# A change to a kernel

A Trainium2 kernel in raw Bass for eight cores. Each change is traced through the code before it is run; then its result is given, and at the end why.

## The inputs

From the reference program:

~~~python
kernel_name = 'mk_macaron_d1_jaxref_1024_54a90f'
def setup_inputs(seed: int = 0):
    np.random.seed(seed)
    _w = jnp.asarray
    def _L0_attn_setup():
        import jax, jax.numpy as jnp
        import numpy as np
        D_IN = 1024
        D_ATT = 1024
        D_OUT = 1024
        N, S = (8, 4096)
        key = jax.random.key(seed)
        ks = jax.random.split(key, 5)
        sc_in = 1.0 / np.sqrt(D_IN)
        sc_att = 1.0 / np.sqrt(D_ATT)
        return {'x': jax.random.normal(ks[0], (N, S, D_IN), dtype=jnp.float32), 'Wq': jax.random.normal(ks[1], (D_IN, D_ATT), dtype=jnp.float32) * sc_in, 'bq': jnp.zeros((D_ATT,), dtype=jnp.float32), 'Wk': jax.random.normal(ks[2], (D_IN, D_ATT), dtype=jnp.float32) * sc_in, 'bk': jnp.zeros((D_ATT,), dtype=jnp.float32), 'Wv': jax.random.normal(ks[3], (D_IN, D_ATT), dtype=jnp.float32) * sc_in, 'bv': jnp.zeros((D_ATT,), dtype=jnp.float32), 'Wo': jax.random.normal(ks[4], (D_ATT, D_OUT), dtype=jnp.float32) * sc_att, 'bo': jnp.zeros((D_OUT,), dtype=jnp.float32)}
    _L0_attn_in = _L0_attn_setup()
    def _L0_ffn_setup():
        import jax, jax.numpy as jnp
        import numpy as np
        D_MODEL = 1024
        key = jax.random.key(seed)
        k_x, k_w, k_a1, k_a2 = jax.random.split(key, 4)
        x = jax.random.normal(k_x, (4, 2048, D_MODEL), dtype=jnp.float32)
        weight = jax.random.normal(k_w, (D_MODEL, D_MODEL), dtype=jnp.float32) * 0.02
        aux_weight1 = jax.random.normal(k_a1, (D_MODEL, D_MODEL), dtype=jnp.float32) * 0.02
        aux_weight2 = jax.random.normal(k_a2, (D_MODEL, D_MODEL), dtype=jnp.float32) * 0.02
        bias = jnp.zeros((D_MODEL,), dtype=jnp.float32)
        return {'x': x, 'weight': weight, 'aux_weight1': aux_weight1, 'aux_weight2': aux_weight2, 'bias': bias}
    _L0_ffn_in = _L0_ffn_setup()
    _d = {
        "L0_attn_x": _L0_attn_in["x"],
        "L0_attn_Wq": _L0_attn_in["Wq"],
        "L0_attn_bq": _L0_attn_in["bq"],
        "L0_attn_Wk": _L0_attn_in["Wk"],
        "L0_attn_bk": _L0_attn_in["bk"],
        "L0_attn_Wv": _L0_attn_in["Wv"],
        "L0_attn_bv": _L0_attn_in["bv"],
        "L0_attn_Wo": _L0_attn_in["Wo"],
        "L0_attn_bo": _L0_attn_in["bo"],
        "L0_ffn_weight": _L0_ffn_in["weight"],
        "L0_ffn_aux_weight1": _L0_ffn_in["aux_weight1"],
        "L0_ffn_aux_weight2": _L0_ffn_in["aux_weight2"],
        "L0_ffn_bias": _L0_ffn_in["bias"],
    }
    _x0 = _d["L0_attn_x"]
    _d["L0_attn_x"] = jax.random.normal(jax.random.fold_in(jax.random.key(seed), 1), (32, 2048, 1024), dtype=_x0.dtype)
    del _x0
    return _d
~~~

## The kernel

This version passes the check below. Parts that the changes do not touch are left out, as marked.

~~~python
import numpy as np
import concourse.bass as bass
import concourse.mybir as mybir
from concourse.bass_utils import run_bass_kernel_spmd
F32 = mybir.dt.float32
BF16 = mybir.dt.bfloat16
AF = mybir.ActivationFunctionType
ALU = mybir.AluOpType
AX = mybir.AxisListType
NCORES = 8
SEQ_PER_CORE = 4
S_LEN = 2048
D = 1024
TILE = 512
NT = SEQ_PER_CORE * S_LEN // TILE
NB = 4 * NT
TPS = S_LEN // TILE
NCH = D // 128
NPE = 6
KLATE = 8 * NT - 8
def build_program():
    nc = bass.Bass("TRN2", target_bir_lowering=False)
    x_d = nc.dram_tensor("x", [SEQ_PER_CORE * S_LEN, D], F32, kind="ExternalInput").ap()
    wt_d = nc.dram_tensor("Wt", [D, D], F32, kind="ExternalInput").ap()
    a1_d = nc.dram_tensor("A1", [D, D], F32, kind="ExternalInput").ap()
    a2_d = nc.dram_tensor("A2", [D, D], F32, kind="ExternalInput").ap()
    wq_d = nc.dram_tensor("Wq", [D, D], F32, kind="ExternalInput").ap()
    wk_d = nc.dram_tensor("Wk", [D, D], F32, kind="ExternalInput").ap()
    wv_d = nc.dram_tensor("Wv", [D, D], F32, kind="ExternalInput").ap()
    wo_d = nc.dram_tensor("Wo", [D, D], F32, kind="ExternalInput").ap()
    bcol_d = {n: nc.dram_tensor(n, [128, NCH], F32, kind="ExternalInput").ap() for n in ("bq", "bk", "bv")}
    brow_d = {n: nc.dram_tensor(n, [D], F32, kind="ExternalInput").ap() for n in ("bo", "bfn")}
    ibf_d = nc.dram_tensor("Ibf", [128, 128], BF16, kind="ExternalInput").ap()
    out_d = nc.dram_tensor("out", [SEQ_PER_CORE * S_LEN, D], F32, kind="ExternalOutput").ap()
    y1sp = nc.dram_tensor("y1sp", [NT, 128, 4 * D], F32, kind="Internal").ap()
    u2sp = nc.dram_tensor("u2sp", [NT, 128, 4 * D], BF16, kind="Internal").ap()
    def sb(name, cols, dt=F32):
        return nc.alloc_sbuf_tensor(name, [128, cols], dt).ap()
    Mb = sb("Mb", NCH * D, BF16)
    W1 = sb("W1", NCH * D, BF16)
    W2 = sb("W2", NCH * D, BF16)
    W3 = sb("W3", NCH * D, BF16)
    XR = [sb(f"xr{i}", 4 * D) for i in range(3)]
    BF, BO = sb("BF", D), sb("BO", D)
    Tr = [sb(f"tr{i}", D) for i in range(4)]
    U = [sb(f"u{i}", D, BF16) for i in range(4)]
    UF = [sb(f"uf{i}", D, BF16) for i in range(4)]
    U2F = [sb(f"u2f{i}", 4 * D, BF16) for i in range(2)]
    ER = [sb(f"er{i}", TILE) for i in range(4)]
    RR = [sb(f"rr{i}", TILE) for i in range(4)]
    W4 = sb("W4", NCH * D, BF16)
    ibf = sb("ibf", 128, BF16)
    bcol = {n: sb(n + "_s", NCH) for n in ("bq", "bk", "bv")}
# ... lines 54 to 58 left out
    rs = {n: [sb(f"rs{n}_{i}", 3) for i in range(4)] for n in (1, 2)}
# ... lines 60 to 64 left out
    PP = [nc.alloc_psum_tensor(f"pp{i}", [128, D], F32).ap() for i in range(4)]
    HB = [PP[i // 2][:, 512 * (i % 2): 512 * (i % 2) + 512] for i in range(8)]
    psT = [HB[6 + i].bitcast(BF16) for i in range(2)]
    sem = nc.alloc_semaphore
    s_ibf, s_bcol, s_bf, s_bo = sem("s_ibf"), sem("s_bcol"), sem("s_bf"), sem("s_bo")
    s_w1 = [[sem(f"s_w1_{h}_{c}") for c in range(NCH)] for h in range(3)]
    s_a2 = [sem(f"s_a2_{c}") for c in range(NCH)]
    s_wk, s_wv, s_wq, s_wo = sem("s_wk"), sem("s_wv"), sem("s_wq"), sem("s_wo")
    s_x = [sem(f"s_x{i}") for i in range(3)]
# ... lines 74 to 80 left out
    s_u2t = [sem(f"s_u2t{i}") for i in range(4)]
    s_u3t = [sem(f"s_u3t{i}") for i in range(4)]
    p_pt, p_m, p_t1, p_f1, p_k, p_v = (sem(n) for n in ("p_pt", "p_m", "p_t1", "p_f1", "p_k", "p_v"))
    p_q, p_o, p_f2, p_last = (sem(n) for n in ("p_q", "p_o", "p_f2", "p_last"))
    a_nb = sem("a_nb")
    a_pt, a_m, a_t1, a_th1, a_n2, a_kr = (sem(n) for n in ("a_pt", "a_m", "a_t1", "a_th1", "a_n2", "a_kr"))
    a_q, a_ln, a_w, a_g, a_th2 = (sem(n) for n in ("a_q", "a_ln", "a_w", "a_g", "a_th2"))
    v_pt, v_m = sem("v_pt"), sem("v_m")
    v_const, v_s1, v_n1, v_b1, v_y1, v_s2, v_kv, v_sum = (
        sem(n) for n in ("v_const", "v_s1", "v_n1", "v_b1", "v_y1", "v_s2", "v_kv", "v_sum"))
    v_qf, v_V, v_bo, v_y2, v_s3, v_bf, v_out, v_last = (
        sem(n) for n in ("v_qf", "v_V", "v_bo", "v_y2", "v_s3", "v_bf", "v_out", "v_last"))
    g_r1, g_r2, g_n3 = sem("g_r1"), sem("g_r2"), sem("g_n3")
    def yslot(k):
        return (k + 1) % 3
    OPAIR = [PP[3], PP[2], PP[1], PP[3]]
    def qbank(k, c):
        return HB[(0, 1, 6, 7)[c % 4] if k == 0 else (1, 4, 6, 2, 4, 7, 1, 6)[c]]
# ... lines 99 to 106 left out
    def U1BUF(b):
        return U[b] if b < 4 else U[b % 2]
    def F1PAIR(b):
        return PP[(1, 2, 0)[b % 3]] if b < NPE else PP[3 - 3 * (b % 2)]
    def turned1(b):
        return 16 * ((b - NPE) // 4 + 1)
    def kbank(c):
        return PP[1 + c % 2][:, 0:512]
    def vbank(c):
        return PP[1 + c % 2][:, 512:1024]
    def sync_program(s):
        s.dma_start(out=ibf, in_=ibf_d).then_inc(s_ibf, 16)
        for n in ("bq", "bk", "bv"):
            s.dma_start(out=bcol[n], in_=bcol_d[n]).then_inc(s_bcol, 16)
        def load_x(k):
            s.dma_start(out=XR[k % 3].rearrange("p (sb d) -> p sb d", d=D),
                        in_=x_d[k * TILE:(k + 1) * TILE, :].rearrange("(sb p) d -> p sb d", p=128),
                        ).then_inc(s_x[k % 3], 16)
        for c in range(NCH):
            s.wait_ge(s_w1[2][c], 16)
        load_x(0)
        s.dma_start(out=BF, in_=brow_d["bfn"].partition_broadcast(128)).then_inc(s_bf, 16)
        for c in range(NCH):
            s.wait_ge(s_a2[c], 16)
        load_x(1)
        s.wait_ge(s_wv, 16)
        load_x(2)
        s.dma_start(out=BO, in_=brow_d["bo"].partition_broadcast(128)).then_inc(s_bo, 16)
        for k in range(NT):
            s.wait_ge(v_y1, 4 * (k + 1))
            s.dma_start(out=y1sp[k], in_=XR[k % 3]).then_inc(s_y1st[k % 3], 16)
            if k == NT - 1:
                s.wait_ge(s_u2st[0], 16)
                for i in range(2):
                    s.dma_start(out=Q0F[i], in_=u2sp[0][:, 2 * D * i: 2 * D * i + 2 * D]).then_inc(s_q0f, 16)
            for q in range(4):
                s.wait_ge(s_u2t[q], 16 * (k + 1))
            s.dma_start(out=u2sp[k], in_=U2F[k % 2]).then_inc(s_u2st[k % 2], 16)
            if k + 3 < NT:
                s.wait_ge(s_y1st[k % 3], 16 * (k // 3 + 1))
                s.wait_ge(a_n2, 4 * (k + 1))
                load_x(k + 3)
        def load_y1(k):
            s.dma_start(out=XR[yslot(k)], in_=y1sp[k]).then_inc(s_y1ld[yslot(k)], 16)
        def load_u2(k):
            s.dma_start(out=U2F[k % 2], in_=u2sp[k]).then_inc(s_u2ld[k % 2], 16)
        for i in range(3):
            s.wait_ge(s_y1st[i], 16 * ((NT + 2 - i) // 3))
        for i in range(2):
            s.wait_ge(s_u2st[i], 16 * (NT // 2))
        s.wait_ge(a_n2, NB)
        load_y1(0)
        load_y1(1)
        s.wait_ge(p_v, 8 * NT)
# ... lines 161 to 187 left out
    def gpsimd_program(g):
        def load_chunk(dst, src, c, done, lo=0, hi=D):
            g.dma_start(out=dst[:, D * c + lo: D * c + hi], in_=src[128 * c: 128 * c + 128, lo:hi]).then_inc(done, 16)
        def load(dst, src, done):
            g.dma_start(out=dst.rearrange("p (c d) -> p c d", d=D),
                        in_=src.rearrange("(c p) d -> p c d", p=128)).then_inc(done, 16)
        for c in range(NCH):
            load_chunk(W2, a1_d, c, s_w1[0][c], 0, 512)
            load_chunk(W1, wt_d, c, s_w1[0][c], 0, 512)
        for c in range(NCH):
            load_chunk(W2, a1_d, c, s_w1[1][c], 512, D)
        for c in range(NCH):
            load_chunk(W1, wt_d, c, s_w1[2][c], 512, D)
        for c in range(NCH):
            load_chunk(W3, a2_d, c, s_a2[c])
        g.wait_ge(v_const, 1)
        def rstd_ln1(b):
            r = rs[1][b % 4]
            g.wait_ge(v_s1, b + 1)
            if b >= 4:
                g.wait_ge(v_n1, b - 3)
            g.tensor_tensor(out=r[:, 1:2], in0=r[:, 0:1], in1=c_mhalf, op=ALU.pow).then_inc(g_r1, 1)
        def rstd_ln2(b):
            r = rs[2][b % 4]
            g.wait_ge(v_s2, b + 1)
            if b >= 4:
                g.wait_ge(a_n2, b - 3)
            g.tensor_tensor(out=r[:, 1:2], in0=r[:, 0:1], in1=c_mhalf, op=ALU.pow).then_inc(g_r2, 1)
        for b in range(4):
            rstd_ln1(b)
        g.wait_ge(p_pt, 16)
        g.wait_ge(s_x[1], 16)
        load(W1, wk_d, s_wk)
        load(W2, wv_d, s_wv)
        rstd_ln1(4)
        rstd_ln1(5)
        for b in range(4):
            rstd_ln2(b)
        rstd_ln1(6)
        rstd_ln2(4)
        rstd_ln1(7)
        rstd_ln2(5)
        rstd_ln1(8)
        g.wait_ge(p_m, 8)
        for j in range(NB):
            if j + 9 < NB:
                rstd_ln1(j + 9)
            if j + 6 < NB:
                rstd_ln2(j + 6)
            if 8 <= j < 8 + NCH:
                load_chunk(W3, wq_d, j - 8, s_wq)
            elif 8 + NCH <= j < 8 + 2 * NCH:
                load_chunk(W4, wo_d, j - 8 - NCH, s_wo)
        def norm3(b):
            m, r = mv[2][b % 4], rs[2][b % 4]
            g.wait_ge(v_s3, b + 1)
            g.tensor_scalar(out=r[:, 0:1], in0=m[:, 1:2], scalar1=1e-5, scalar2=None, op0=ALU.add)
            g.tensor_scalar(out=r[:, 2:3], in0=m[:, 0:1], scalar1=-1.0, scalar2=None, op0=ALU.mult)
            g.drain()
            g.tensor_tensor(out=r[:, 1:2], in0=r[:, 0:1], in1=c_mhalf, op=ALU.pow)
            g.drain()
            if b >= 4:
                g.wait_ge(s_u3t[b % 4], 16 * (b // 4))
            g.tensor_scalar(out=U[b % 4], in0=XR[yslot(b // 4)][:, D * (b % 4): D * (b % 4) + D], scalar1=r[:, 2:3],
                            scalar2=r[:, 1:2], op0=ALU.add, op1=ALU.mult).then_inc(g_n3, 1)
        g.wait_ge(a_n2, NB)
        for q in range(4):
            g.wait_ge(s_u1t[q], turned1(NB - 4 + q))
            g.wait_ge(s_u2t[q], 16 * (NB // 4))
        for b in range(NB):
            norm3(b)
    def tensor_program(t):
        def p_matmuls(mlo, h, loaded, count):
            for c in range(NCH):
                if loaded is not None:
                    t.wait_ge(loaded[c], count)
                for m in range(mlo, mlo + 4):
                    if h == 1 and c == 0:
                        if m % 2 == 0:
                            t.wait_ge(a_pt, m // 2 + 1)
                        else:
                            t.wait_ge(v_pt, m // 2 + 1)
                    ins = t.matmul(out=HB[m], lhsT=W2[:, D * c + 128 * m: D * c + 128 * m + 128],
                                   rhs=W1[:, D * c + 512 * h: D * c + 512 * h + 512],
                                   start=(c == 0), stop=(c == NCH - 1))
                    if c == NCH - 1:
                        ins.then_inc(p_pt, 1)
        p_matmuls(0, 0, s_w1[0], 32)
        p_matmuls(4, 0, s_w1[1], 16)
        p_matmuls(0, 1, s_w1[2], 16)
        p_matmuls(4, 1, None, 0)
        def m_matmul(m, h, c, bank):
            return t.matmul(out=bank, lhsT=W4[:, D * c + 128 * m: D * c + 128 * m + 128],
                            rhs=W3[:, D * c + 512 * h: D * c + 512 * h + 512],
                            start=(c == 0), stop=(c == NCH - 1))
        for c in range(NCH):
            t.wait_ge(s_a2[c], 16)
            for m in range(4):
                if c == 0:
                    t.wait_ge(a_pt, 5 + m)
                    t.wait_ge(v_pt, 5 + m)
                for h in range(2):
                    ins = m_matmul(m, h, c, HB[2 * m + h])
                if c == NCH - 1:
                    ins.then_inc(p_m, 1)
        def chunk_matmul(bank, w, c, fm):
            for d in range(NCH):
                ins = t.matmul(out=bank, lhsT=w[:, D * d + 128 * c: D * d + 128 * c + 128],
                               rhs=fm[:, TILE * d: TILE * d + TILE], start=(d == 0), stop=(d == NCH - 1))
            return ins
        def ffn1(b):
            if b >= NPE + 2:
                t.wait_ge(v_b1, b - 1)
            elif b == NPE + 1:
                t.wait_ge(v_b1, NPE)
            elif b == NPE:
                t.wait_ge(a_t1, NPE)
            elif b >= 3:
                t.wait_ge(v_b1, b - 2)
            if b < NPE:
                t.wait_ge(a_t1, b + 1)
            else:
                t.wait_ge(s_u1t[b % 4], turned1(b))
            for h in range(2):
                for c in range(NCH):
                    if b == 0 and h == 0 and c == 0:
                        t.wait_ge(v_m, 4)
                    if b == 0 and h == 0:
                        t.wait_ge(a_m, max(c + 1, 6))
                    ins = t.matmul(out=F1PAIR(b)[:, 512 * h: 512 * h + 512],
                                   lhsT=UF[b % 4][:, 128 * c: 128 * c + 128],
                                   rhs=Mb[:, D * c + 512 * h: D * c + 512 * h + 512],
                                   start=(c == 0), stop=(c == NCH - 1))
            ins.then_inc(p_f1, 1)
        def k_chunk(k, c):
            if c == 0:
                for q in range(4):
                    t.wait_ge(s_u2t[q], 16 * (k + 1))
            n = 8 * k + c
            if n >= 2:
                t.wait_ge(a_kr, n - 1)
            else:
                t.wait_ge(v_b1, 4 + n)
            chunk_matmul(kbank(c), W1, c, U2F[k % 2]).then_inc(p_k, 1)
        def v_chunk(k, c):
            n = 8 * k + c
            if n >= 2:
                t.wait_ge(v_kv, n - 1)
            chunk_matmul(vbank(c), W2, c, U2F[k % 2]).then_inc(p_v, 1)
        def m_rows(m):
            if m == 7:
                t.wait_ge(a_m, 5)
            else:
                t.wait_ge(a_m, m - 3)
                t.wait_ge(v_m, m - 3)
            for h in range(2):
                for c in range(NCH):
                    ins = m_matmul(m, h, c, PP[(m - 4) % 3][:, 512 * h: 512 * h + 512])
            ins.then_inc(p_m, 1)
        def u1_transpose(b):
            if b == 0:
                t.wait_ge(s_ibf, 16)
                t.wait_ge(a_m, 4)
            elif b == 1:
                t.wait_ge(v_m, 4)
            else:
                t.wait_ge(a_t1, b - 1)
            t.wait_ge(v_n1, b + 1)
            for c in range(NCH):
                ins = t.transpose(out=psT[b % 2][:, 128 * c: 128 * c + 128], in_=U1BUF(b)[:, 128 * c: 128 * c + 128],
                                  identity=ibf)
            ins.then_inc(p_t1, 1)
        m_rows(4)
        m_rows(5)
        u1_transpose(0)
        m_rows(6)
# ... lines 364 to 369 left out
        u1_transpose(4)
        ffn1(2)
        u1_transpose(5)
        for b in range(3, NPE):
            ffn1(b)
        def q_chunk(k, c):
            if c == 0:
                if k == 0:
# ... lines 378 to 462 left out
        for j in range(NB - 4):
            k, q = j // 4, j % 4
            k_chunk(k, 2 * q)
            if j == 0:
                t.wait_ge(s_wv, 16)
            v_chunk(k, 2 * q)
            if j + 6 < NB:
                ffn1(j + 6)
            k_chunk(k, 2 * q + 1)
            v_chunk(k, 2 * q + 1)
# ... lines 473 to 501 left out
        for q in range(4):
            ffn2(NT - 1, q)
    def scalar_program(a):
        for h in range(2):
            for m in range(0, NCH, 2):
                a.wait_ge(p_pt, 8 * h + m + 1)
                a.activation(out=W4[:, D * m + 512 * h: D * m + 512 * h + 512], in_=HB[m],
                             func=AF.Copy).then_inc(a_pt, 1)
        def u1_turn(b):
            a.wait_ge(v_n1, b + 1)
            a.wait_ge(p_f1, b - 3)
            a.dma_start(out=UF[b % 4].rearrange("p (c t) -> p c t", t=128), in_=U1BUF(b),
                        transpose=True).then_inc(s_u1t[b % 4], 16)
# ... lines 515 to 517 left out
        def m_out(m):
            a.wait_ge(p_m, m + 1)
            a.activation(out=Mb[:, D * m: D * m + D], in_=PP[(m - 4) % 3], func=AF.Copy).then_inc(a_m, 1)
        def u1_out(b):
            a.wait_ge(p_t1, b + 1)
            if b >= 4:
                a.wait_ge(p_f1, b - 3)
            a.activation(out=UF[b % 4], in_=psT[b % 2], func=AF.Copy).then_inc(a_t1, 1)
        def tanh1(b):
            a.wait_ge(v_b1, b + 1)
            a.activation(out=Tr[b % 4], in_=Tr[b % 4], func=AF.Tanh).then_inc(a_th1, 1)
        def norm2(b):
            a.wait_ge(g_r2, b + 1)
            if b >= 2:
                a.wait_ge(s_u2t[(b - 2) % 4], 16 * ((b - 2) // 4 + 1))
            else:
                a.wait_ge(p_t1, b + 3)
            a.activation(out=nb[b % 4], in_=rs[2][b % 4][:, 2:3], func=AF.Copy,
                         scale=rs[2][b % 4][:, 1:2]).then_inc(a_nb, 1)
            a.wait_ge(a_nb, b + 1)
            a.activation(out=U[2 + b % 2], in_=XR[(b // 4) % 3][:, D * (b % 4): D * (b % 4) + D], func=AF.Identity,
                         bias=nb[b % 4], scale=rs[2][b % 4][:, 1:2]).then_inc(a_n2, 1)
        def u2_turn(b):
            k = b // 4
            a.wait_ge(a_n2, b + 1)
            if k >= 2 and b % 4 == 0:
                a.wait_ge(p_v, 8 * (k - 1))
                a.wait_ge(s_u2st[k % 2], 16 * (k // 2))
            fm = U2F[k % 2].rearrange("p (c t) -> p c t", t=TILE)
            a.dma_start(out=fm[:, :, 128 * (b % 4): 128 * (b % 4) + 128], in_=U[2 + b % 2],
                        transpose=True).then_inc(s_u2t[b % 4], 16)
        def k_out(k, c):
            n = 8 * k + c
            a.wait_ge(p_k, n + 1)
            if n >= KLATE:
                a.wait_ge(v_kv, n - 1)
            elif n >= 4:
                a.wait_ge(v_kv, n - 3)
            a.activation(out=ER[kslot(n)], in_=kbank(c), func=AF.Exp, bias=bcol["bk"][:, c:c + 1], scale=1.0)
            a.activation(out=RR[kslot(n)], in_=kbank(c), func=AF.Relu, bias=bcol["bk"][:, c:c + 1],
                         scale=1.0).then_inc(a_kr, 1)
# ... lines 559 to 567 left out
        u1_out(4)
        tanh1(1)
        u1_out(5)
        norm2(0)
        u2_turn(0)
        tanh1(2)
        norm2(1)
        u2_turn(1)
        tanh1(3)
        norm2(2)
        u2_turn(2)
        norm2(3)
        u2_turn(3)
        tanh1(4)
        u1_turn(6)
        tanh1(5)
        u1_turn(7)
        norm2(4)
        u2_turn(4)
        def q_out(k, c):
            n = 8 * k + c
            a.wait_ge(p_q, n + 1)
            if k == 0:
                if c < 2:
                    a.wait_ge(v_kv, KLATE)
                else:
                    a.wait_ge(v_V, c - 1)
            else:
                a.wait_ge(v_kv, 8 * NT)
                a.wait_ge(v_V, n - 3)
            a.activation(out=ER[qslot(n)], in_=qbank(k, c), func=AF.Exp, bias=bcol["bq"][:, c:c + 1], scale=1.0)
            a.activation(out=RR[qslot(n)], in_=qbank(k, c), func=AF.Relu, bias=bcol["bq"][:, c:c + 1],
                         scale=1.0).then_inc(a_q, 1)
# ... lines 601 to 618 left out
        def u3_turn(b):
            a.wait_ge(g_n3, b + 1)
            a.wait_ge(p_f1, NB)
            if b >= 4:
                a.wait_ge(p_f2, b - 3)
            a.dma_start(out=UF[b % 4].rearrange("p (c t) -> p c t", t=128), in_=U[b % 4],
                        transpose=True).then_inc(s_u3t[b % 4], 16)
        a.wait_ge(s_bcol, 48)
        for j in range(NB - 4):
            k, q = j // 4, j % 4
            k_out(k, 2 * q)
            if j + 8 < NB:
                u1_turn(j + 8)
            if j + 5 < NB:
                norm2(j + 5)
            if j + 6 < NB:
                tanh1(j + 6)
            k_out(k, 2 * q + 1)
            if j + 5 < NB:
                u2_turn(j + 5)
        a.wait_ge(v_sum, 1)
        q_out(0, 0)
        k_out(NT - 1, 0)
# ... lines 642 to 720 left out
        for h in range(2):
            a.wait_ge(v_bf, NB + h)
            a.activation(out=Tf[3][:, 512 * h: 512 * h + 512], in_=Tf[3][:, 512 * h: 512 * h + 512],
                         func=AF.Tanh).then_inc(a_th2, 1)
    def vector_program(v):
        v.memset(c_mhalf, -0.5)
        v.memset(c_eps6, 1e-6).then_inc(v_const, 1)
        for h in range(2):
            for m in range(1, NCH, 2):
                v.wait_ge(p_pt, 8 * h + m + 1)
                v.tensor_copy(out=W4[:, D * m + 512 * h: D * m + 512 * h + 512], in_=HB[m]).then_inc(v_pt, 1)
        def moments(rows, w, m):
            v.bn_stats(out=w[:, 0:6], in_=rows[:, 0:512])
            v.bn_stats(out=w[:, 6:12], in_=rows[:, 512:1024])
            v.drain()
            return v.bn_aggr(out=m, in_=w)
        def xrows(b):
            return XR[(b // 4) % 3][:, D * (b % 4): D * (b % 4) + D]
        def yrows(b):
            return XR[yslot(b // 4)][:, D * (b % 4): D * (b % 4) + D]
        def stats1(b):
            if b % 4 == 0:
                v.wait_ge(s_x[(b // 4) % 3], 16 * (b // 12 + 1))
            v.wait_ge(v_s1, b)
            moments(xrows(b), bst[0], mv[1][b % 4])
            v.drain()
            v.tensor_scalar(out=rs[1][b % 4][:, 0:1], in0=mv[1][b % 4][:, 1:2], scalar1=1e-5, scalar2=None,
                            op0=ALU.add).then_inc(v_s1, 1)
        def norm1(b):
            v.wait_ge(g_r1, b + 1)
            if b >= NPE + 2:
                v.wait_ge(s_u1t[(b - 2) % 4], turned1(b - 2))
            elif b >= 6:
                v.wait_ge(p_t1, b - 1)
            elif b >= 4:
                v.wait_ge(p_t1, b - 3)
            v.tensor_scalar(out=U1BUF(b), in0=xrows(b), scalar1=mv[1][b % 4][:, 0:1], scalar2=rs[1][b % 4][:, 1:2],
                            op0=ALU.subtract, op1=ALU.mult).then_inc(v_n1, 1)
        def bias1(b):
            v.wait_ge(p_f1, b + 1)
            v.tensor_tensor(out=Tr[b % 4], in0=F1PAIR(b), in1=BF, op=ALU.add).then_inc(v_b1, 1)
        def resid1(b):
            v.wait_ge(a_th1, b + 1)
            v.scalar_tensor_tensor(out=xrows(b), in0=Tr[b % 4], scalar=0.5, in1=xrows(b),
                                   op0=ALU.mult, op1=ALU.add).then_inc(v_y1, 1)
        def stats2(b):
            if b >= 4:
                v.wait_ge(a_n2, b - 3)
            v.wait_ge(v_y1, b + 1)
            v.wait_ge(v_s2, b)
            moments(xrows(b), bst[1], mv[2][b % 4])
            v.drain()
            v.tensor_scalar(out=rs[2][b % 4][:, 2:3], in0=mv[2][b % 4][:, 0:1], scalar1=-1.0, scalar2=None, op0=ALU.mult)
            v.tensor_scalar(out=rs[2][b % 4][:, 0:1], in0=mv[2][b % 4][:, 1:2], scalar1=1e-5, scalar2=None,
                            op0=ALU.add).then_inc(v_s2, 1)
        def k_feature(k, c):
            n = 8 * k + c
            v.wait_ge(a_kr, n + 1)
            v.scalar_tensor_tensor(out=ER[kslot(n)], in0=ER[kslot(n)], scalar=1.0, in1=RR[kslot(n)],
                                   op0=ALU.min, op1=ALU.add, accum_out=KsumP[:, n:n + 1])
            v.drain()
        def kv_product(k, c):
            n = 8 * k + c
            v.wait_ge(p_v, n + 1)
            v.scalar_tensor_tensor(out=RR[kslot(n)], in0=vbank(c), scalar=1.0, in1=ER[kslot(n)],
                                   op0=ALU.mult, op1=ALU.mult, accum_out=KVP[:, n:n + 1]).then_inc(v_kv, 1)
        def sequence_sums(i):
# ... lines 788 to 795 left out
            v.tensor_tensor(out=bvK, in0=bcol["bv"], in1=Ks, op=ALU.mult)
            v.drain()
            v.tensor_tensor(out=KVs, in0=KVs, in1=bvK, op=ALU.add).then_inc(v_sum, 1)
        stats1(0)
        stats1(1)
        for m in range(4):
            v.wait_ge(p_m, m + 1)
            v.tensor_copy(out=Mb[:, D * m + 512: D * m + D], in_=HB[2 * m + 1]).then_inc(v_m, 1)
        norm1(0)
        norm1(1)
        stats1(2)
        stats1(3)
        norm1(2)
        norm1(3)
        stats1(4)
        norm1(4)
        stats1(5)
        norm1(5)
        v.wait_ge(s_bf, 16)
        v.wait_ge(s_bcol, 48)
        bias1(0)
        bias1(1)
        resid1(0)
        stats2(0)
        bias1(2)
        resid1(1)
        stats2(1)
        bias1(3)
        resid1(2)
        stats2(2)
        resid1(3)
        stats2(3)
        bias1(4)
        stats1(6)
        resid1(4)
        norm1(6)
        stats2(4)
        bias1(5)
        stats1(7)
        resid1(5)
        norm1(7)
        stats2(5)
        stats1(8)
        def q_feature(k, c):
            n = 8 * k + c
            v.wait_ge(a_q, n + 1)
            v.scalar_tensor_tensor(out=ER[qslot(n)], in0=ER[qslot(n)], scalar=1.0, in1=RR[qslot(n)],
                                   op0=ALU.min, op1=ALU.add).then_inc(v_qf, 1)
        def attend(k, c):
            n = 8 * k + c
# ... lines 846 to 879 left out
        def resid3(b):
            v.wait_ge(a_th2, b + 1)
            v.wait_ge(g_n3, b + 1)
            v.scalar_tensor_tensor(out=yrows(b), in0=Tf[b % 4], scalar=0.5, in1=yrows(b),
                                   op0=ALU.mult, op1=ALU.add).then_inc(v_out, 1)
        for j in range(NB - 4):
            k, q = j // 4, j % 4
            if j + 8 < NB:
                norm1(j + 8)
            k_feature(k, 2 * q)
            kv_product(k, 2 * q)
            if j + 6 < NB:
                bias1(j + 6)
            if j + 9 < NB:
                stats1(j + 9)
            if j + 6 < NB:
                resid1(j + 6)
            k_feature(k, 2 * q + 1)
            kv_product(k, 2 * q + 1)
            if j + 6 < NB:
                stats2(j + 6)
            if j % 16 == 15:
                sequence_sums(j // 16)
        v.wait_ge(v_sum, 1)
# ... lines 904 to 1024 left out
def kernel(L0_attn_x, L0_attn_Wq, L0_attn_bq, L0_attn_Wk, L0_attn_bk,
# ... lines 1026 to 1033 left out
    W = np.asarray(L0_ffn_weight, np.float32)
# ... lines 1035 to 1059 left out
~~~

## The check

Each version is built for the chip and then run in the instruction-level simulator with its race detector on. The run must end, and the outputs must be finite and agree with the reference within bounds. A version can fail by a data race, a semaphore race, a deadlock, NaN or inf, wrong values, a read of memory that it has not written, or a refusal by the build. The simulator fills memory that was never written with NaN and refuses most reads of bytes that still belong to an earlier tile.

## Change 1, to the kernel above

~~~diff
--- before.py
+++ after.py
@@ -16,7 +16,7 @@
 NB = 4 * NT
 TPS = S_LEN // TILE
 NCH = D // 128
-NPE = 6
+NPE = 7
 KLATE = 8 * NT - 8
 def build_program():
     nc = bass.Bass("TRN2", target_bir_lowering=False)
@@ -65,9 +65,15 @@
     PP = [nc.alloc_psum_tensor(f"pp{i}", [128, D], F32).ap() for i in range(4)]
     HB = [PP[i // 2][:, 512 * (i % 2): 512 * (i % 2) + 512] for i in range(8)]
     psT = [HB[6 + i].bitcast(BF16) for i in range(2)]
+    A1F = [XR[c // 4][:, D * (c % 4): D * (c % 4) + D] for c in range(NCH)]
+    WT0F = [XR[2][:, 512 * c: 512 * c + 512] for c in range(NCH)]
+    WT1F = Tr
+    A2F = [XR[2 - c // 4][:, D * (c % 4): D * (c % 4) + D] for c in range(NCH)]
     sem = nc.alloc_semaphore
     s_ibf, s_bcol, s_bf, s_bo = sem("s_ibf"), sem("s_bcol"), sem("s_bf"), sem("s_bo")
-    s_w1 = [[sem(f"s_w1_{h}_{c}") for c in range(NCH)] for h in range(3)]
+    s_a1 = [sem(f"s_a1_{c}") for c in range(NCH)]
+    s_wt0 = [sem(f"s_wt0_{c}") for c in range(NCH)]
+    s_wt1 = [sem(f"s_wt1_{i}") for i in range(4)]
     s_a2 = [sem(f"s_a2_{c}") for c in range(NCH)]
     s_wk, s_wv, s_wq, s_wo = sem("s_wk"), sem("s_wv"), sem("s_wq"), sem("s_wo")
     s_x = [sem(f"s_x{i}") for i in range(3)]
@@ -83,6 +89,8 @@
     p_pt, p_m, p_t1, p_f1, p_k, p_v = (sem(n) for n in ("p_pt", "p_m", "p_t1", "p_f1", "p_k", "p_v"))
     p_q, p_o, p_f2, p_last = (sem(n) for n in ("p_q", "p_o", "p_f2", "p_last"))
     a_nb = sem("a_nb")
+    a_cast, v_cast = sem("a_cast"), sem("v_cast")
+    p_t2, a_t2, g_n2 = sem("p_t2"), sem("a_t2"), sem("g_n2")
     a_pt, a_m, a_t1, a_th1, a_n2, a_kr = (sem(n) for n in ("a_pt", "a_m", "a_t1", "a_th1", "a_n2", "a_kr"))
     a_q, a_ln, a_w, a_g, a_th2 = (sem(n) for n in ("a_q", "a_ln", "a_w", "a_g", "a_th2"))
     v_pt, v_m = sem("v_pt"), sem("v_m")
@@ -111,23 +119,46 @@
     def turned1(b):
         return 16 * ((b - NPE) // 4 + 1)
     def kbank(c):
-        return PP[1 + c % 2][:, 0:512]
+        return PP[2 - c % 2][:, 0:512]
     def vbank(c):
-        return PP[1 + c % 2][:, 512:1024]
+        return PP[2 - c % 2][:, 512:1024]
+    ACT_A2, DVE_A2 = (0, 2, 4, 6), (1, 3, 5, 7)
+    def due(lead, j):
+        return range(lead(j - 1) + 1, min(lead(j) + 1, NB))
+    def lead_n1(j):
+        return j + 7 if j < 7 else j + 8
+    def lead_s1(j):
+        return j + 8 if j < 6 else j + 9
+    def lead_s2(j):
+        return j + 5 if j < 1 else j + 6
+    def lead_n2(j):
+        return j + 4 if j < 2 else j + 5
     def sync_program(s):
-        s.dma_start(out=ibf, in_=ibf_d).then_inc(s_ibf, 16)
-        for n in ("bq", "bk", "bv"):
-            s.dma_start(out=bcol[n], in_=bcol_d[n]).then_inc(s_bcol, 16)
         def load_x(k):
             s.dma_start(out=XR[k % 3].rearrange("p (sb d) -> p sb d", d=D),
                         in_=x_d[k * TILE:(k + 1) * TILE, :].rearrange("(sb p) d -> p sb d", p=128),
                         ).then_inc(s_x[k % 3], 16)
         for c in range(NCH):
-            s.wait_ge(s_w1[2][c], 16)
+            s.dma_start(out=A1F[c], in_=a1_d[128 * c: 128 * c + 128, :]).then_inc(s_a1[c], 16)
+            s.dma_start(out=WT0F[c], in_=wt_d[128 * c: 128 * c + 128, 0:512]).then_inc(s_wt0[c], 16)
+        for i in range(4):
+            s.dma_start(out=WT1F[i].rearrange("p (c d) -> p c d", d=512),
+                        in_=wt_d[256 * i: 256 * i + 256, 512:D].rearrange("(c p) d -> p c d", p=128),
+                        ).then_inc(s_wt1[i], 16)
+        for c in range(NCH):
+            if c < 4:
+                s.wait_ge(v_cast, 4 * c + 3)
+            else:
+                s.wait_ge(a_cast, c + 1)
+                s.wait_ge(v_cast, 2 * c + 2)
+            s.dma_start(out=A2F[c], in_=a2_d[128 * c: 128 * c + 128, :]).then_inc(s_a2[c], 16)
+        s.dma_start(out=ibf, in_=ibf_d).then_inc(s_ibf, 16)
+        for n in ("bq", "bk", "bv"):
+            s.dma_start(out=bcol[n], in_=bcol_d[n]).then_inc(s_bcol, 16)
         load_x(0)
         s.dma_start(out=BF, in_=brow_d["bfn"].partition_broadcast(128)).then_inc(s_bf, 16)
-        for c in range(NCH):
-            s.wait_ge(s_a2[c], 16)
+        s.wait_ge(a_cast, NCH + 4)
+        s.wait_ge(v_cast, 2 * NCH + 8)
         load_x(1)
         s.wait_ge(s_wv, 16)
         load_x(2)
@@ -139,12 +170,18 @@
                 s.wait_ge(s_u2st[0], 16)
                 for i in range(2):
                     s.dma_start(out=Q0F[i], in_=u2sp[0][:, 2 * D * i: 2 * D * i + 2 * D]).then_inc(s_q0f, 16)
-            for q in range(4):
-                s.wait_ge(s_u2t[q], 16 * (k + 1))
+            if k == 0:
+                s.wait_ge(a_t2, 4)
+            else:
+                for q in range(4):
+                    s.wait_ge(s_u2t[q], 16 * k)
             s.dma_start(out=u2sp[k], in_=U2F[k % 2]).then_inc(s_u2st[k % 2], 16)
             if k + 3 < NT:
                 s.wait_ge(s_y1st[k % 3], 16 * (k // 3 + 1))
-                s.wait_ge(a_n2, 4 * (k + 1))
+                if k == 0:
+                    s.wait_ge(g_n2, 4)
+                else:
+                    s.wait_ge(a_n2, 4 * k)
                 load_x(k + 3)
         def load_y1(k):
             s.dma_start(out=XR[yslot(k)], in_=y1sp[k]).then_inc(s_y1ld[yslot(k)], 16)
@@ -154,7 +191,7 @@
             s.wait_ge(s_y1st[i], 16 * ((NT + 2 - i) // 3))
         for i in range(2):
             s.wait_ge(s_u2st[i], 16 * (NT // 2))
-        s.wait_ge(a_n2, NB)
+        s.wait_ge(a_n2, NB - 4)
         load_y1(0)
         load_y1(1)
         s.wait_ge(p_v, 8 * NT)
@@ -191,16 +228,10 @@
         def load(dst, src, done):
             g.dma_start(out=dst.rearrange("p (c d) -> p c d", d=D),
                         in_=src.rearrange("(c p) d -> p c d", p=128)).then_inc(done, 16)
-        for c in range(NCH):
-            load_chunk(W2, a1_d, c, s_w1[0][c], 0, 512)
-            load_chunk(W1, wt_d, c, s_w1[0][c], 0, 512)
-        for c in range(NCH):
-            load_chunk(W2, a1_d, c, s_w1[1][c], 512, D)
-        for c in range(NCH):
-            load_chunk(W1, wt_d, c, s_w1[2][c], 512, D)
-        for c in range(NCH):
-            load_chunk(W3, a2_d, c, s_a2[c])
         g.wait_ge(v_const, 1)
+        g.wait_ge(p_pt, 16)
+        load(W1, wk_d, s_wk)
+        load(W2, wv_d, s_wv)
         def rstd_ln1(b):
             r = rs[1][b % 4]
             g.wait_ge(v_s1, b + 1)
@@ -210,30 +241,43 @@
         def rstd_ln2(b):
             r = rs[2][b % 4]
             g.wait_ge(v_s2, b + 1)
-            if b >= 4:
-                g.wait_ge(a_n2, b - 3)
+            if 4 <= b < 8:
+                g.wait_ge(g_n2, b - 3)
+            elif b >= 8:
+                g.wait_ge(a_n2, b - 7)
             g.tensor_tensor(out=r[:, 1:2], in0=r[:, 0:1], in1=c_mhalf, op=ALU.pow).then_inc(g_r2, 1)
-        for b in range(4):
-            rstd_ln1(b)
-        g.wait_ge(p_pt, 16)
-        g.wait_ge(s_x[1], 16)
-        load(W1, wk_d, s_wk)
-        load(W2, wv_d, s_wv)
+        def norm2_first(b):
+            if b < 2:
+                g.wait_ge(p_t1, b + 3)
+            else:
+                g.wait_ge(p_t2, b - 1)
+            g.wait_ge(g_r2, b + 1)
+            g.tensor_scalar(out=U[2 + b % 2], in0=XR[0][:, D * b: D * b + D], scalar1=rs[2][b][:, 2:3],
+                            scalar2=rs[2][b][:, 1:2], op0=ALU.add, op1=ALU.mult).then_inc(g_n2, 1)
+        rstd_ln1(0)
+        rstd_ln1(1)
+        rstd_ln1(2)
+        rstd_ln1(3)
         rstd_ln1(4)
         rstd_ln1(5)
-        for b in range(4):
-            rstd_ln2(b)
         rstd_ln1(6)
+        rstd_ln1(7)
+        rstd_ln2(0)
+        norm2_first(0)
+        rstd_ln2(1)
+        norm2_first(1)
+        rstd_ln2(2)
+        norm2_first(2)
+        rstd_ln2(3)
+        norm2_first(3)
         rstd_ln2(4)
-        rstd_ln1(7)
+        rstd_ln1(8)
         rstd_ln2(5)
-        rstd_ln1(8)
-        g.wait_ge(p_m, 8)
-        for j in range(NB):
-            if j + 9 < NB:
-                rstd_ln1(j + 9)
-            if j + 6 < NB:
-                rstd_ln2(j + 6)
+        for j in range(1, NB):
+            for b in due(lead_s1, j):
+                rstd_ln1(b)
+            for b in due(lead_s2, j):
+                rstd_ln2(b)
             if 8 <= j < 8 + NCH:
                 load_chunk(W3, wq_d, j - 8, s_wq)
             elif 8 + NCH <= j < 8 + 2 * NCH:
@@ -250,18 +294,23 @@
                 g.wait_ge(s_u3t[b % 4], 16 * (b // 4))
             g.tensor_scalar(out=U[b % 4], in0=XR[yslot(b // 4)][:, D * (b % 4): D * (b % 4) + D], scalar1=r[:, 2:3],
                             scalar2=r[:, 1:2], op0=ALU.add, op1=ALU.mult).then_inc(g_n3, 1)
-        g.wait_ge(a_n2, NB)
+        g.wait_ge(a_n2, NB - 4)
         for q in range(4):
             g.wait_ge(s_u1t[q], turned1(NB - 4 + q))
-            g.wait_ge(s_u2t[q], 16 * (NB // 4))
+            g.wait_ge(s_u2t[q], 16 * (NB // 4 - 1))
         for b in range(NB):
             norm3(b)
     def tensor_program(t):
-        def p_matmuls(mlo, h, loaded, count):
+        def p_matmuls(h):
             for c in range(NCH):
-                if loaded is not None:
-                    t.wait_ge(loaded[c], count)
-                for m in range(mlo, mlo + 4):
+                if h == 0:
+                    t.wait_ge(a_cast, c + 1)
+                    t.wait_ge(v_cast, 2 * c + 1)
+                elif c % 2 == 0:
+                    t.wait_ge(v_cast, 2 * NCH + 1 + c // 2)
+                for m in range(NCH):
+                    if h == 0 and m == 4:
+                        t.wait_ge(v_cast, 2 * c + 2)
                     if h == 1 and c == 0:
                         if m % 2 == 0:
                             t.wait_ge(a_pt, m // 2 + 1)
@@ -272,16 +321,17 @@
                                    start=(c == 0), stop=(c == NCH - 1))
                     if c == NCH - 1:
                         ins.then_inc(p_pt, 1)
-        p_matmuls(0, 0, s_w1[0], 32)
-        p_matmuls(4, 0, s_w1[1], 16)
-        p_matmuls(0, 1, s_w1[2], 16)
-        p_matmuls(4, 1, None, 0)
+        p_matmuls(0)
+        p_matmuls(1)
         def m_matmul(m, h, c, bank):
             return t.matmul(out=bank, lhsT=W4[:, D * c + 128 * m: D * c + 128 * m + 128],
                             rhs=W3[:, D * c + 512 * h: D * c + 512 * h + 512],
                             start=(c == 0), stop=(c == NCH - 1))
         for c in range(NCH):
-            t.wait_ge(s_a2[c], 16)
+            if c in ACT_A2:
+                t.wait_ge(a_cast, NCH + 1 + c // 2)
+            else:
+                t.wait_ge(v_cast, 2 * NCH + 5 + c // 2)
             for m in range(4):
                 if c == 0:
                     t.wait_ge(a_pt, 5 + m)
@@ -295,13 +345,14 @@
                 ins = t.matmul(out=bank, lhsT=w[:, D * d + 128 * c: D * d + 128 * c + 128],
                                rhs=fm[:, TILE * d: TILE * d + TILE], start=(d == 0), stop=(d == NCH - 1))
             return ins
-        def ffn1(b):
+        def ffn1(b, between=None):
             if b >= NPE + 2:
                 t.wait_ge(v_b1, b - 1)
             elif b == NPE + 1:
-                t.wait_ge(v_b1, NPE)
+                t.wait_ge(a_t1, NPE)
+                t.wait_ge(a_t2, 4)
             elif b == NPE:
-                t.wait_ge(a_t1, NPE)
+                t.wait_ge(v_b1, NPE - 1)
             elif b >= 3:
                 t.wait_ge(v_b1, b - 2)
             if b < NPE:
@@ -318,16 +369,22 @@
                                    lhsT=UF[b % 4][:, 128 * c: 128 * c + 128],
                                    rhs=Mb[:, D * c + 512 * h: D * c + 512 * h + 512],
                                    start=(c == 0), stop=(c == NCH - 1))
-            ins.then_inc(p_f1, 1)
+                if h == 1:
+                    ins.then_inc(p_f1, 1)
+                elif between is not None:
+                    u2_transpose(between)
         def k_chunk(k, c):
             if c == 0:
-                for q in range(4):
-                    t.wait_ge(s_u2t[q], 16 * (k + 1))
+                if k == 0:
+                    t.wait_ge(a_t2, 4)
+                else:
+                    for q in range(4):
+                        t.wait_ge(s_u2t[q], 16 * k)
             n = 8 * k + c
             if n >= 2:
                 t.wait_ge(a_kr, n - 1)
             else:
-                t.wait_ge(v_b1, 4 + n)
+                t.wait_ge(v_b1, 5 + 2 * n)
             chunk_matmul(kbank(c), W1, c, U2F[k % 2]).then_inc(p_k, 1)
         def v_chunk(k, c):
             n = 8 * k + c
@@ -357,6 +414,16 @@
                 ins = t.transpose(out=psT[b % 2][:, 128 * c: 128 * c + 128], in_=U1BUF(b)[:, 128 * c: 128 * c + 128],
                                   identity=ibf)
             ins.then_inc(p_t1, 1)
+        def u2_transpose(q):
+            t.wait_ge(g_n2, q + 1)
+            if q < 2:
+                t.wait_ge(a_t1, NPE - 1 + q)
+            else:
+                t.wait_ge(a_t2, q - 1)
+            for c in range(NCH):
+                ins = t.transpose(out=psT[(NPE + q) % 2][:, 128 * c: 128 * c + 128],
+                                  in_=U[2 + q % 2][:, 128 * c: 128 * c + 128], identity=ibf)
+            ins.then_inc(p_t2, 1)
         m_rows(4)
         m_rows(5)
         u1_transpose(0)
@@ -370,8 +437,14 @@
         u1_transpose(4)
         ffn1(2)
         u1_transpose(5)
-        for b in range(3, NPE):
-            ffn1(b)
+        ffn1(3)
+        u1_transpose(6)
+        u2_transpose(0)
+        ffn1(4)
+        u2_transpose(1)
+        ffn1(5)
+        u2_transpose(2)
+        ffn1(6, between=3)
         def q_chunk(k, c):
             if c == 0:
                 if k == 0:
@@ -466,7 +539,7 @@
             if j == 0:
                 t.wait_ge(s_wv, 16)
             v_chunk(k, 2 * q)
-            if j + 6 < NB:
+            if 1 <= j < NB - 6:
                 ffn1(j + 6)
             k_chunk(k, 2 * q + 1)
             v_chunk(k, 2 * q + 1)
@@ -502,11 +575,23 @@
         for q in range(4):
             ffn2(NT - 1, q)
     def scalar_program(a):
-        for h in range(2):
-            for m in range(0, NCH, 2):
-                a.wait_ge(p_pt, 8 * h + m + 1)
-                a.activation(out=W4[:, D * m + 512 * h: D * m + 512 * h + 512], in_=HB[m],
-                             func=AF.Copy).then_inc(a_pt, 1)
+        for c in range(NCH):
+            a.wait_ge(s_a1[c], 16)
+            a.activation(out=W2[:, D * c: D * c + 512], in_=A1F[c][:, 0:512], func=AF.Copy).then_inc(a_cast, 1)
+        def p_out(m, h):
+            a.wait_ge(p_pt, 8 * h + m + 1)
+            a.activation(out=W4[:, D * m + 512 * h: D * m + 512 * h + 512], in_=HB[m], func=AF.Copy).then_inc(a_pt, 1)
+        def a2_cast(c):
+            a.wait_ge(s_a2[c], 16)
+            a.activation(out=W3[:, D * c: D * c + D], in_=A2F[c], func=AF.Copy).then_inc(a_cast, 1)
+        for m in range(0, NCH, 2):
+            p_out(m, 0)
+        a2_cast(0)
+        a2_cast(2)
+        for m in range(0, NCH, 2):
+            p_out(m, 1)
+        a2_cast(4)
+        a2_cast(6)
         def u1_turn(b):
             a.wait_ge(v_n1, b + 1)
             a.wait_ge(p_f1, b - 3)
@@ -528,24 +613,28 @@
             a.activation(out=Tr[b % 4], in_=Tr[b % 4], func=AF.Tanh).then_inc(a_th1, 1)
         def norm2(b):
             a.wait_ge(g_r2, b + 1)
-            if b >= 2:
-                a.wait_ge(s_u2t[(b - 2) % 4], 16 * ((b - 2) // 4 + 1))
-            else:
-                a.wait_ge(p_t1, b + 3)
+            if b >= 6:
+                a.wait_ge(s_u2t[(b - 2) % 4], 16 * ((b - 2) // 4))
+            else:
+                a.wait_ge(p_t2, b - 1)
             a.activation(out=nb[b % 4], in_=rs[2][b % 4][:, 2:3], func=AF.Copy,
                          scale=rs[2][b % 4][:, 1:2]).then_inc(a_nb, 1)
-            a.wait_ge(a_nb, b + 1)
+            a.wait_ge(a_nb, b - 3)
             a.activation(out=U[2 + b % 2], in_=XR[(b // 4) % 3][:, D * (b % 4): D * (b % 4) + D], func=AF.Identity,
                          bias=nb[b % 4], scale=rs[2][b % 4][:, 1:2]).then_inc(a_n2, 1)
         def u2_turn(b):
             k = b // 4
-            a.wait_ge(a_n2, b + 1)
+            a.wait_ge(a_n2, b - 3)
             if k >= 2 and b % 4 == 0:
                 a.wait_ge(p_v, 8 * (k - 1))
                 a.wait_ge(s_u2st[k % 2], 16 * (k // 2))
             fm = U2F[k % 2].rearrange("p (c t) -> p c t", t=TILE)
             a.dma_start(out=fm[:, :, 128 * (b % 4): 128 * (b % 4) + 128], in_=U[2 + b % 2],
                         transpose=True).then_inc(s_u2t[b % 4], 16)
+        def u2_out(q):
+            a.wait_ge(p_t2, q + 1)
+            a.activation(out=U2F[0].rearrange("p (c t) -> p c t", t=TILE)[:, :, 128 * q: 128 * q + 128],
+                         in_=psT[(NPE + q) % 2].rearrange("p (c t) -> p c t", t=128), func=AF.Copy).then_inc(a_t2, 1)
         def k_out(k, c):
             n = 8 * k + c
             a.wait_ge(p_k, n + 1)
@@ -568,22 +657,22 @@
         u1_out(4)
         tanh1(1)
         u1_out(5)
-        norm2(0)
-        u2_turn(0)
         tanh1(2)
-        norm2(1)
-        u2_turn(1)
+        u1_out(6)
+        u2_out(0)
         tanh1(3)
-        norm2(2)
-        u2_turn(2)
-        norm2(3)
-        u2_turn(3)
+        u2_out(1)
+        u1_turn(7)
         tanh1(4)
-        u1_turn(6)
+        u2_out(2)
         tanh1(5)
-        u1_turn(7)
+        u2_out(3)
+        tanh1(6)
+        a.wait_ge(s_bcol, 48)
+        k_out(0, 0)
         norm2(4)
         u2_turn(4)
+        k_out(0, 1)
         def q_out(k, c):
             n = 8 * k + c
             a.wait_ge(p_q, n + 1)
@@ -623,19 +712,18 @@
                 a.wait_ge(p_f2, b - 3)
             a.dma_start(out=UF[b % 4].rearrange("p (c t) -> p c t", t=128), in_=U[b % 4],
                         transpose=True).then_inc(s_u3t[b % 4], 16)
-        a.wait_ge(s_bcol, 48)
-        for j in range(NB - 4):
+        for j in range(1, NB - 4):
             k, q = j // 4, j % 4
             k_out(k, 2 * q)
-            if j + 8 < NB:
-                u1_turn(j + 8)
-            if j + 5 < NB:
-                norm2(j + 5)
+            for b in due(lead_n1, j):
+                u1_turn(b)
+            for b in due(lead_n2, j):
+                norm2(b)
             if j + 6 < NB:
                 tanh1(j + 6)
             k_out(k, 2 * q + 1)
-            if j + 5 < NB:
-                u2_turn(j + 5)
+            for b in due(lead_n2, j):
+                u2_turn(b)
         a.wait_ge(v_sum, 1)
         q_out(0, 0)
         k_out(NT - 1, 0)
@@ -725,10 +813,32 @@
     def vector_program(v):
         v.memset(c_mhalf, -0.5)
         v.memset(c_eps6, 1e-6).then_inc(v_const, 1)
-        for h in range(2):
-            for m in range(1, NCH, 2):
-                v.wait_ge(p_pt, 8 * h + m + 1)
-                v.tensor_copy(out=W4[:, D * m + 512 * h: D * m + 512 * h + 512], in_=HB[m]).then_inc(v_pt, 1)
+        for c in range(NCH):
+            v.wait_ge(s_wt0[c], 16)
+            v.tensor_copy(out=W1[:, D * c: D * c + 512], in_=WT0F[c]).then_inc(v_cast, 1)
+            v.wait_ge(s_a1[c], 16)
+            v.tensor_copy(out=W2[:, D * c + 512: D * c + D], in_=A1F[c][:, 512:D]).then_inc(v_cast, 1)
+        def wt1_cast(i):
+            v.wait_ge(s_wt1[i], 16)
+            v.tensor_copy(out=W1[:, 2 * D * i: 2 * D * i + 2 * D].rearrange("p (c d) -> p c d", d=D)[:, :, 512:D],
+                          in_=WT1F[i].rearrange("p (c d) -> p c d", d=512)).then_inc(v_cast, 1)
+        def p_out(m, h):
+            v.wait_ge(p_pt, 8 * h + m + 1)
+            v.tensor_copy(out=W4[:, D * m + 512 * h: D * m + 512 * h + 512], in_=HB[m]).then_inc(v_pt, 1)
+        def a2_cast(c):
+            v.wait_ge(s_a2[c], 16)
+            v.tensor_copy(out=W3[:, D * c: D * c + D], in_=A2F[c]).then_inc(v_cast, 1)
+        wt1_cast(0)
+        for m in range(1, NCH, 2):
+            p_out(m, 0)
+        for i in range(1, 4):
+            wt1_cast(i)
+        a2_cast(1)
+        a2_cast(3)
+        for m in range(1, NCH, 2):
+            p_out(m, 1)
+        a2_cast(5)
+        a2_cast(7)
         def moments(rows, w, m):
             v.bn_stats(out=w[:, 0:6], in_=rows[:, 0:512])
             v.bn_stats(out=w[:, 6:12], in_=rows[:, 512:1024])
@@ -764,8 +874,10 @@
             v.scalar_tensor_tensor(out=xrows(b), in0=Tr[b % 4], scalar=0.5, in1=xrows(b),
                                    op0=ALU.mult, op1=ALU.add).then_inc(v_y1, 1)
         def stats2(b):
-            if b >= 4:
-                v.wait_ge(a_n2, b - 3)
+            if 4 <= b < 8:
+                v.wait_ge(g_n2, b - 3)
+            elif b >= 8:
+                v.wait_ge(a_n2, b - 7)
             v.wait_ge(v_y1, b + 1)
             v.wait_ge(v_s2, b)
             moments(xrows(b), bst[1], mv[2][b % 4])
@@ -796,46 +908,58 @@
             v.tensor_tensor(out=bvK, in0=bcol["bv"], in1=Ks, op=ALU.mult)
             v.drain()
             v.tensor_tensor(out=KVs, in0=KVs, in1=bvK, op=ALU.add).then_inc(v_sum, 1)
+        def m_out(m):
+            v.wait_ge(p_m, m + 1)
+            v.tensor_copy(out=Mb[:, D * m + 512: D * m + D], in_=HB[2 * m + 1]).then_inc(v_m, 1)
         stats1(0)
         stats1(1)
-        for m in range(4):
-            v.wait_ge(p_m, m + 1)
-            v.tensor_copy(out=Mb[:, D * m + 512: D * m + D], in_=HB[2 * m + 1]).then_inc(v_m, 1)
+        stats1(2)
+        stats1(3)
+        m_out(0)
+        m_out(1)
+        m_out(2)
+        m_out(3)
         norm1(0)
         norm1(1)
-        stats1(2)
-        stats1(3)
         norm1(2)
         norm1(3)
         stats1(4)
         norm1(4)
         stats1(5)
         norm1(5)
+        stats1(6)
+        stats1(7)
         v.wait_ge(s_bf, 16)
         v.wait_ge(s_bcol, 48)
+        v.wait_ge(v_cast, 2 * NCH + 4)
         bias1(0)
+        resid1(0)
         bias1(1)
-        resid1(0)
         stats2(0)
+        resid1(1)
         bias1(2)
-        resid1(1)
+        norm1(6)
         stats2(1)
+        resid1(2)
         bias1(3)
-        resid1(2)
         stats2(2)
         resid1(3)
+        bias1(4)
         stats2(3)
-        bias1(4)
-        stats1(6)
+        norm1(7)
+        bias1(5)
         resid1(4)
-        norm1(6)
+        bias1(6)
         stats2(4)
-        bias1(5)
-        stats1(7)
+        stats1(8)
+        k_feature(0, 0)
+        kv_product(0, 0)
         resid1(5)
-        norm1(7)
+        norm1(8)
         stats2(5)
-        stats1(8)
+        k_feature(0, 1)
+        kv_product(0, 1)
+        resid1(6)
         def q_feature(k, c):
             n = 8 * k + c
             v.wait_ge(a_q, n + 1)
@@ -882,22 +1006,22 @@
             v.wait_ge(g_n3, b + 1)
             v.scalar_tensor_tensor(out=yrows(b), in0=Tf[b % 4], scalar=0.5, in1=yrows(b),
                                    op0=ALU.mult, op1=ALU.add).then_inc(v_out, 1)
-        for j in range(NB - 4):
+        for j in range(1, NB - 4):
             k, q = j // 4, j % 4
-            if j + 8 < NB:
-                norm1(j + 8)
+            for b in due(lead_n1, j):
+                norm1(b)
             k_feature(k, 2 * q)
             kv_product(k, 2 * q)
             if j + 6 < NB:
                 bias1(j + 6)
-            if j + 9 < NB:
-                stats1(j + 9)
+            for b in due(lead_s1, j):
+                stats1(b)
             if j + 6 < NB:
                 resid1(j + 6)
             k_feature(k, 2 * q + 1)
             kv_product(k, 2 * q + 1)
-            if j + 6 < NB:
-                stats2(j + 6)
+            for b in due(lead_s2, j):
+                stats2(b)
             if j % 16 == 15:
                 sequence_sums(j // 16)
         v.wait_ge(v_sum, 1)
~~~

### Trace

1. The diff, in order.
   - Constants: `NPE` goes from 6 to 7.
   - New staging views: `A1F` on `XR[0..1]`, `WT0F` on `XR[2]`, `WT1F` on `Tr`, `A2F` on `XR[2]` and `XR[1]`. New semaphores: `s_a1`, `s_wt0`, `s_wt1`, `a_cast`, `v_cast`, `p_t2`, `a_t2`, `g_n2`.
   - `kbank`/`vbank` swap `PP[1]` and `PP[2]`. `due` and four `lead_*` functions appear.
   - sync: weights load as F32, `load_x` is gated on casts, and u2 waits are one turn lower.
   - gpsimd: weight loads go, `norm2_first` for blocks 0 to 3 is added, the waits on `s_x[1]` and `p_m` go.
   - tensor: `p_matmuls` waits change; `u1_transpose(6)` and `u2_transpose` are added; `ffn1(6)` moves before the loop.
   - scalar and vector: casts are added, prologues reordered, and loops start at j=1 using `due`.

2. Are staging bytes overwritten before their cast? `v_cast` counts `WT0F[c]` as 2c+1 and the right half of `A1F[c]` as 2c+2. `A2F[c]` for c<4 covers `WT0F[2c]` and `WT0F[2c+1]`; the latter's cast is 2(2c+1)+1 = 4c+3, the value waited for. For c=4..7, `A2F[c]` is exactly `A1F[c]`, and the waits are `a_cast` c+1 and `v_cast` 2c+2. `load_x(0)` follows `a_cast` 8 and `v_cast` 16. `load_x(1)` and `load_x(2)` follow 12 and 24 (16+4+4). `Tr` is next written by `bias1(0)`, after `wt1_cast` on the same engine and a wait for 20. All covered.

3. Does each weight matmul follow its cast? h=0 waits `a_cast` c+1 and `v_cast` 2c+1, then 2c+2 at m=4. h=1 waits 17+c//2 at even c; `wt1_cast(i)` makes 17+i and fills chunks 2i and 2i+1. In the M stage, chunk 0 waits `a_cast` 9, chunk 6 waits 12, chunk 1 waits `v_cast` 21, chunk 7 waits 24. These match the cast order. The gpsimd loads over `W1` and `W2` follow `p_pt` 16.

4. Does removing `g.wait_ge(p_m, 8)` expose `W3`? At j=8 gpsimd has passed waits on `v_s2`, which follow `p_f1`. The first `ffn1(0)` pass waits `a_m` 8, so every M row is behind it. Closed by that chain.

5. PSUM reuse. `ffn1(6)` uses `PP[1]`, last used by block 3, and waits `v_b1` 4. `ffn1(7)` uses `PP[0]`, last used by block 5, and waits 6. `ffn1(8)` uses `PP[3]` and waits `a_t1` 7 and `a_t2` 4. `kbank(0)` is `PP[2]`, last block 4, `v_b1` 5; `kbank(1)` is `PP[1]`, last block 6, `v_b1` 7. `u2_transpose(0)` writes `psT[1]` after `a_t1` 6, `u2_transpose(1)` writes `psT[0]` after 7, and 2 and 3 wait `a_t2` 1 and 2. No collision in these lines. The waits of `q_chunk` and `o_block` are left out, so the swap's effect there is not judged.

6. Can the new prologues block? `u2_transpose(0)` needs `g_n2` 1, thus `stats2(0)`, thus `resid1(0)`, which needs `ffn1(0)` and `tanh1(0)`. `u2_transpose(1)` needs `stats2(1)`, behind `norm1(6)` (needs `p_t1` 5, already issued). `u2_transpose(3)` needs `stats2(3)`, behind `bias1(4)`, and `ffn1(4)` precedes it on TensorE. `u1_turn(7)` needs `norm1(7)`, after `stats2(3)` and so after `tanh1(3)`, which scalar issues earlier. gpsimd `rstd_ln1(8)` follows `stats1(8)` and `rstd_ln2(4)`, whose producers vector issues earlier. No cycle appears in the printed lines.

7. Do the prologues and the `due` lists meet without gap or overlap? `lead_s1(0)` = 8: vector and gpsimd both finish block 8 before the loop, and j=1 gives 9. `lead_s2(0)` = 5: both finish 5, and j=1 gives 6. `lead_n2(0)` = 4: scalar finishes `norm2(4)`, and j=1 gives 5. `lead_n1(0)` = 7 and `lead_n1(1)` = 8, so `due(lead_n1, 1)` = range(8, 9). Scalar has done `u1_turn(7)` and issues `u1_turn(8)` at j=1, which agrees.

8. Vector does not agree. Its prologue has `norm1(6)`, `norm1(7)`, and then, between `resid1(5)` and `stats2(5)`, `norm1(8)`. The loop at j=1 executes `for b in due(lead_n1, j): norm1(b)`, again with b=8. So block 8 is normalised twice. At j=2 it gives 9, at j=7 it gives 14 and 15, then one per trip; only block 8 repeats.

9. Is the repetition harmless, since the values are equal? Both write `U1BUF(8)` = `U[0]` from unchanged `XR[2]` rows, since `resid1(8)` comes at j=2. But each ends in `.then_inc(v_n1, 1)`. The first raises `v_n1` to 9, enough for `u1_turn(8)`, which waits `v_n1` 9 and `p_f1` 5 and then reads `U[0]` by DMA. The second `norm1(8)` waits only `g_r1` 9 and `p_t1` 7, both already met. Nothing orders its write against that DMA's read, because the wait on `s_u1t` starts at b>=9.

10. Is there some indirect edge? Scalar reaches `u1_turn(8)` after `k_out(0,2)`, which needs `p_k` 3; `k_chunk(0,2)` needs `a_kr` 1, a scalar event. Between the two `norm1(8)` calls vector runs `stats2(5)`, `k_feature(0,1)`, `kv_product(0,1)` and `resid1(6)`, none of which waits for `s_u1t[0]`; nor does scalar wait for a vector event after the second call. The engines run independently unless a semaphore joins them, as the Trainium skill's "Trainium Architecture — The Big Picture" states. The pair is unordered.

11. The count stays one high afterwards. The second `norm1(8)` makes `v_n1` 10, which is what `u1_turn(9)` waits for. `norm1(9)` runs at vector j=2 and writes `U[1]`; scalar at j=2 may issue the DMA before or during that write. `tanh1(7)` at j=1 waits `v_b1` 8, which places scalar after the second `norm1(8)` but not after `norm1(9)`. Later blocks inherit the shift: `u1_turn(b)` is released by `norm1(b-1)`. Stale rows of `U` can then reach `UF`, and the values would also be wrong.

12. Ranking. Staging, matmul inputs, printed PSUM reuse and printed prologue order all close. The doubled `norm1(8)` leaves an unordered write and DMA read of `U[0]` at once, then `U[1]` and onwards, on every build. The race detector should meet this before the final comparison could show finite wrong values. The forecast is a data race.

Verdict before the run: it fails with a data race (chance of passing: 4 in 100).

### Result

The version failed with a data race.

~~~text
RaceCondition: Single-core race (core 0)
WRITE(u0) without proper synchronization with prior op READ(u0) that updates s_u1t0 to 16, but this WRITE only waited on s_u1t0 >= 0. The prior op is SDMA packets on HWDGE queue of Activation (qActDynamicHW) engines 0,1,2,3,4,5,6,7,8,9,10,11,12,13,14,15 (#2 on engine 0).
Prior Instruction I-9012 : ACT DmaTransposeAnt out=[dt.bfloat16@uf0_set:[[1024, 128], [128, 8], [1, 128]]] in=[dt.bfloat16@u0_set:[[1024, 128], [1, 1024]]] tile_src_rows=16 tile_src_cols=128  update:S[s_u1t0]+=16
Current Instruction I-12152 : DVE TensorScalarPtr out=[dt.bfloat16@u0_set:[[1024, 128], [1, 1024]]] in=[dt.float32@xr2_set:[[4096, 128], [1, 1024]], dt.float32@mv1_0_set:[[2, 128], [1, 1]], dt.float32@rs1_0_set+1:[[3, 128], [1, 1]]] op0=AluOpType.subtract reverse0=False op1=AluOpType.mult reverse1=False apply_transpose=False is_tensor_scalar_addr=False is_scalar_tensor_tensor=False is_tensor_tensor_scan=False negate_second_output=False  update:S[v_n1]++1
~~~

## Trying a fix

Steps 8 to 10 of the trace found this fault. `I-12152` is the second `norm1(8)`, writing `u0` from `xr2` and raising `v_n1`; `I-9012` is `u1_turn(8)`, whose `s_u1t0` count of 16 that write never awaits. Dropping the prologue call leaves one, where `lead_n1` puts it.

~~~diff
--- before.py
+++ after.py
@@ -956,5 +956,4 @@
         kv_product(0, 0)
         resid1(5)
-        norm1(8)
         stats2(5)
         k_feature(0, 1)
~~~

Block 8 is then normalised once, so `v_n1` reaches b + 1 only at `norm1(b)`, and `u1_turn(8)` follows the sole write. That write needs `g_r1` 9 and `p_t1` 7, both produced before it, so no cycle appears. Later writes to `U[0]` wait for `s_u1t`. The remaining risk is a second fault in the left-out `q_chunk` and `o_block` waits after the bank swap. Chance of passing: 88 in 100.

The patched version passed the check.

The run confirms that one call of `norm1(8)` is enough: no race or deadlock remains, and the left-out `q_chunk` and `o_block` waits, an open risk in the forecast, hold in the simulator. The patched version was not run on a chip. The patch cures the fault. It adds no wait and gives up only the early place of `norm1(8)` in the vector prologue; no other printed place needs mending.

## Why change 1 failed

The rule behind the message: for a buffer that a DMA reads, as here, a compute write must be ordered after the DMA's completion, for instance by its own wait on the increment that the DMA posts or through a chain of other waits. Before the change the vector prologue ended its `norm1` calls at block 7 and the loop began with block 8 at j=0, so each block was written once, before its `u1_turn`.

The reported pair rewrites equal values, but the doubled count could harm a chip (not run): it lets `u1_turn(9)` read `U[1]` before `norm1(9)` has written it. The Trainium skill's "Trainium Architecture — The Big Picture" says the engines run in parallel and synchronise only through semaphores.

The trace in hindsight. The forecast was right, and by the reported cause. Step 8 decided it by running `due` against the vector prologue; step 9 named `U[0]`, the DMA read and the missing `s_u1t` wait, as the message does.

Step 7 is false on one count: "`lead_s2(0)` = 5: both finish 5, and j=1 gives 6". `lead_s2(1)` is 7, so j=1 gives blocks 6 and 7. Vector and gpsimd use the same list, so nothing fails from it.

Step 11's fault, the count one high, is absent from the patched version, where `norm1(8)` runs once. Step 5 left the unseen `q_chunk` and `o_block` waits open; the patched version's pass settles them for the simulator only.

To carry over. When a software-pipelined prologue is re-cut against a computed loop range, list the block indices issued by each engine on both sides of the seam; a repeated call rewrites a released buffer and also shifts its semaphore count for every later consumer.
